# A change to a kernel

A Trainium2 kernel in Tile. Each change is traced through the code before it is run; then its result is given, and at the end why.

## The inputs

From the reference program:

~~~python
kernel_name = 'mk_seq_preln_d2_jaxref_r8_551a5b'
~~~

The reference program's inputs, by name, type and shape:

~~~text
L0_attn_x: float32 [4, 512, 128]
L0_attn_norm_m_w: float32 [128]
L0_attn_in_proj_w: float32 [512, 128]
L0_attn_conv_w: float32 [256, 1, 4]
L0_attn_conv_b: float32 [256]
L0_attn_x_proj_w: float32 [33, 256]
L0_attn_dt_w: float32 [256, 1]
L0_attn_dt_b: float32 [256]
L0_attn_A_log: float32 [256, 16]
L0_attn_D_skip: float32 [256]
L0_attn_out_proj_w: float32 [128, 256]
L0_attn_norm_attn_w: float32 [128]
L0_attn_q_w: float32 [128, 128]
L0_attn_k_w: float32 [64, 128]
L0_attn_v_w: float32 [64, 128]
L0_attn_o_w: float32 [128, 128]
L0_attn_norm_ffn_w: float32 [128]
L0_attn_gate_w: float32 [341, 128]
L0_attn_up_w: float32 [341, 128]
L0_attn_down_w: float32 [128, 341]
L0_ffn_W_fc: float32 [512, 128]
L0_ffn_ln_w: float32 [512]
L0_ffn_ln_b: float32 [512]
L0_ffn_W_proj: float32 [128, 512]
L1_attn_W_in: float32 [128, 512]
L1_attn_conv_w: float32 [4, 1, 256]
L1_attn_conv_b: float32 [256]
L1_attn_W_x: float32 [256, 96]
L1_attn_W_dt: float32 [64, 256]
L1_attn_b_dt: float32 [256]
L1_attn_A_log: float32 [256, 16]
L1_attn_D: float32 [256]
L1_attn_W_out: float32 [256, 128]
L1_ffn_router_w: float32 [128, 8]
L1_ffn_router_b: float32 [8]
L1_ffn_w1: float32 [8, 128, 1024]
L1_ffn_w2: float32 [8, 512, 128]
~~~

## The kernel

This version passes the check below.

~~~python
from contextlib import ExitStack
import concourse.bass as bass
import concourse.tile as tile
from concourse import mybir
from concourse._compat import with_exitstack
from concourse.masks import make_causal_mask, make_identity
F32 = mybir.dt.float32
I32 = mybir.dt.int32
BF16 = mybir.dt.bfloat16
U32 = mybir.dt.uint32
AF = mybir.ActivationFunctionType
ALU = mybir.AluOpType
AX = mybir.AxisListType
PSUM = bass.MemoryType.PSUM
DRAM = bass.MemoryType.DRAM
P = 128
B, T, D = 4, 512, 128
NT = T // P
INNER, NB = 256, 2
NS, KC = 16, 4
DTR1 = 64
HEADS, HD = 4, 32
FFN = 341
FCH = [(0, 128), (128, 128), (256, 85)]
HID, NHC = 512, 4
E, EF = 8, 512
NX = NT + E - 1
WX = 2 * EF + (EF // P) * D
NG = 2
SCALE = HD ** -0.5
NEG = -1e30
_WIDTHS = [
    ("norm_m", 1), ("norm_a", 1), ("norm_f", 1),
    ("cb0", NB), ("db0", NB), ("al0", NB * NS), ("ds0", NB),
    ("lnw", NHC), ("lnb", NHC),
    ("cb1", NB), ("db1", NB), ("al1", NB * NS), ("ds1", NB),
]
COLS, _at = {}, 0
for _n, _w in _WIDTHS:
    COLS[_n] = (_at, _w)
    _at += _w
NV = _at
class Net:
    def __init__(self, ctx, tc, a, out):
        self.tc, self.nc, self.a, self.out = tc, tc.nc, a, out
        pool = lambda name, bufs, **k: ctx.enter_context(tc.tile_pool(name=name, bufs=bufs, **k))
        self.const = pool("const", 1)
        self.tok = pool("tok", 2)
        self.feat = pool("feat", 2)
        self.scan = pool("scan", 2)
        self.small = pool("small", 2)
        self.p_mm = pool("p_mm", 3, space=PSUM)
        self.p_b = pool("p_b", 2, space=PSUM)
        self.p_y = pool("p_y", 1, space=PSUM)
        self.dram = pool("dram", 2, space=DRAM)
        self.x = [None] * B
    def c(self, name, shape, dtype=F32):
        return self.const.tile(shape, dtype, tag=name, name=name)
    def t4(self, name, bufs=None):
        return self.tok.tile([P, NT, D], F32, tag=name, name=name, bufs=bufs)
    def ft(self, name, shape, bufs=None, tag=None):
        return self.feat.tile(shape, F32, tag=tag or name, name=name, bufs=bufs)
    def big(self, name, shape):
        return self.ft(name, shape, tag="big")
    def mm(self, name):
        return self.p_mm.tile([P, T], F32, tag="mm", name=name)
    def mm4(self, name):
        return self.p_mm.tile([P, NT, D], F32, tag="mm", name=name)
    def sm(self, name, shape, bufs=None):
        return self.small.tile(shape, F32, tag=name, name=name, bufs=bufs)
    def vec(self, name):
        at, w = COLS[name]
        return self.vecs[:, at:at + w]
    def load(self, name, shape, view=None):
        t = self.c(f"w_{name}", shape)
        self.nc.sync.dma_start(out=t, in_=self.a[name] if view is None else view)
        return t
    def rows(self, name, chunks):
        w = self.a[name].shape[1]
        return self.load(name, [P, chunks, w], self.a[name].rearrange("(c p) n -> p c n", p=P))
    def setup(self):
        nc = self.nc
        self.load_x(0)
        self.vecs = self.load("vecs", [P, NV])
        self.taps, self.wz, self.step, self.wbc, self.neg_a = [], [], [], [], []
        self.projections(0, "in_proj_t", 1)
        self.ident = self.c("ident", [P, P])
        make_identity(nc, self.ident)
        self.causal = self.c("causal", [P, P])
        make_causal_mask(nc, self.causal, mask_val=NEG)
        self.nhalf = self.c("nhalf", [P, NT])
        nc.gpsimd.memset(self.nhalf, -0.5)
        self.ones = self.c("ones", [P, P])
        nc.gpsimd.memset(self.ones, 1.0)
        self.index = self.c("index", [P, NT, E])
        nc.gpsimd.iota(
            self.index, pattern=[[0, NT], [1, E]], base=-E, channel_multiplier=0,
            allow_small_or_imprecise_dtypes=True,
        )
        for layer in range(2):
            ex = self.c(f"expa{layer}", [P, NB * NS])
            nc.scalar.activation(ex, self.vec(f"al{layer}"), AF.Exp)
            na = self.c(f"nega{layer}", [P, NB * NS])
            nc.vector.tensor_scalar(na, ex, -1.0, None, ALU.mult)
            self.neg_a.append(na)
        pick = self.c("pick", [96, NS])
        nc.vector.tensor_tensor(pick, self.ident[:96, 0:NS], self.ident[:96, 32:32 + NS], ALU.add)
        nc.vector.tensor_tensor(pick, pick, self.ident[:96, 64:64 + NS], ALU.add)
        self.sel = self.c("sel", [96, NS, P], BF16)
        nc.vector.tensor_copy(self.sel, pick.unsqueeze(2).to_broadcast([96, NS, P]))
        self.xpad = []
        for k in range(2):
            t = self.c(f"xpad{k}", [P, KC - 1 + T])
            nc.gpsimd.memset(t[:, 0:KC - 1], 0.0)
            self.xpad.append(t)
        self.decay = []
        for k in range(3):
            t = self.c(f"decay{k}", [P, NG, T])
            nc.gpsimd.memset(t[:, :, 0:1], 0.0)
            self.decay.append(t)
        self.wout0 = self.rows("out_proj_t", NB)
        for b in range(1, B):
            self.load_x(b)
        self.wq = self.load("q_t", [D, D])
        self.wk = self.c("w_k_rep", [D, HEADS, HD])
        kt = self.a["k_t"]
        for h in range(HEADS):
            g = h // 2
            nc.sync.dma_start(out=self.wk[:, h, :], in_=kt[:, g * HD:(g + 1) * HD])
        self.wv = self.load("v_t", [D, 2 * HD])
        self.wo = self.load("o_t", [D, D])
        self.wg = self.load("gate_t", [D, FFN])
        self.wu = self.load("up_t", [D, FFN])
        self.wd = self.c("w_down", [P, len(FCH), D])
        for i, (f0, fn) in enumerate(FCH):
            nc.sync.dma_start(out=self.wd[:fn, i, :], in_=self.a["down_t"][f0:f0 + fn, :])
        raw = self.big("raw_fc", [D, HID])
        nc.sync.dma_start(out=raw, in_=self.a["fc_t"])
        self.wfc = self.ternary("fc", raw, [D, HID])
        raw = self.big("raw_pr", [P, NHC, D])
        nc.sync.dma_start(out=raw, in_=self.a["proj_t"].rearrange("(c p) n -> p c n", p=P))
        self.wpr = self.ternary("pr", raw, [P, NHC, D])
        self.projections(1, "win1", DTR1)
        self.wout1 = self.rows("wout1", NB)
        self.wr = self.load("router_w", [D, E])
        self.br = self.load("router_b", [P, E], self.a["router_b"].partition_broadcast(P))
        self.before = self.c("before", [P, P], BF16)
        nc.gpsimd.memset(self.before, 1.0)
        nc.gpsimd.affine_select(
            out=self.before, in_=self.before, pattern=[[1, P]], compare_op=ALU.is_gt,
            fill=0.0, base=0, channel_multiplier=-1,
        )
        self.ones_b = self.c("ones_b", [P, P], BF16)
        nc.gpsimd.memset(self.ones_b, 1.0)
        self.steps_k = self.c("steps_k", [P, E, NT])
        nc.gpsimd.iota(
            self.steps_k, pattern=[[0, E], [P, NT]], base=0, channel_multiplier=0,
            allow_small_or_imprecise_dtypes=True,
        )
        self.slot = self.c("slot", [P, NX, E])
        nc.gpsimd.iota(
            self.slot, pattern=[[1, NX], [0, E]], base=0, channel_multiplier=0,
            allow_small_or_imprecise_dtypes=True,
        )
        zero = self.big("zero", [P, NX, D])
        nc.gpsimd.memset(zero, 0.0)
        self.sorted = []
        for k in range(2):
            d = self.dram.tile([NX * P, D], F32, tag=f"sorted{k}", name=f"sorted{k}", bufs=1)
            nc.sync.dma_start(out=d.rearrange("(j p) d -> p j d", p=P), in_=zero)
            self.sorted.append(d)
    def projections(self, layer, win, dtr):
        nc = self.nc
        self.wz.append(self.load(f"z{layer}", [D, INNER], self.a[win][:, INNER:]))
        wx = self.ft("raw_in", [D, INNER], tag="pr", bufs=4)
        nc.sync.dma_start(out=wx, in_=self.a[win][:, :INNER])
        row = self.big("raw_cw", [P, KC, INNER])
        nc.sync.dma_start(
            out=row.rearrange("p k n -> p (k n)"), in_=self.a["cw_rows"][layer].partition_broadcast(P)
        )
        w = self.c(f"taps{layer}", [P, KC, INNER])
        nc.vector.tensor_tensor(w, row, wx.unsqueeze(1).to_broadcast([P, KC, INNER]), ALU.mult)
        self.taps.append(w)
        bc = self.ft("raw_bc", [P, NB, 2 * NS], tag="qT", bufs=1)
        nc.sync.dma_start(out=bc, in_=self.a[f"bc{layer}"].rearrange("(c p) n -> p c n", p=P))
        w = self.c(f"wbc{layer}", [P, NB, P])
        nc.gpsimd.memset(w, 0.0)
        for k in range(3):
            nc.gpsimd.tensor_copy(w[:, :, 32 * k:32 * k + NS], bc[:, :, 0:NS])
        nc.gpsimd.tensor_copy(w[:, :, 96:96 + NS], bc[:, :, NS:2 * NS])
        self.wbc.append(w)
        down = self.ft("raw_down", [DTR1, INNER], tag="pr", bufs=4)
        up = self.ft("raw_up", [DTR1, INNER], tag="pr", bufs=4)
        nc.sync.dma_start(out=down[:dtr], in_=self.a[f"down{layer}"])
        nc.sync.dma_start(out=up[:dtr], in_=self.a[f"up{layer}"])
        ps = self.mm("step_ps").rearrange("p (c n) -> p c n", c=NB)
        for c in range(NB):
            nc.tensor.matmul(
                ps[:, c, :], lhsT=down[:dtr, c * P:(c + 1) * P], rhs=up[:dtr], start=True, stop=True
            )
        w = self.c(f"step{layer}", [P, NB, INNER])
        nc.scalar.copy(w, ps)
        self.step.append(w)
    def ternary(self, name, raw, shape):
        nc = self.nc
        col = self.c(f"abs_{name}", [P, 1])
        nc.vector.tensor_reduce(
            col, raw, AX.X if len(shape) == 2 else AX.XY, ALU.add, apply_absolute_value=True
        )
        ps = self.mm(f"abs_ps_{name}")
        nc.tensor.matmul(ps[:, 0:1], lhsT=self.ones, rhs=col, start=True, stop=True)
        thr = self.c(f"thr_{name}", [P, 1])
        nc.vector.tensor_scalar(thr, ps[:, 0:1], 0.5 / (D * HID), 0.5e-6, ALU.mult, ALU.add)
        nthr = self.c(f"nthr_{name}", [P, 1])
        nc.vector.tensor_scalar(nthr, thr, -1.0, None, ALU.mult)
        low = self.big(f"low_{name}", shape)
        nc.vector.tensor_scalar(low, raw, nthr, None, ALU.is_lt)
        w = self.c(f"tern_{name}", shape)
        nc.vector.scalar_tensor_tensor(w, raw, thr, low, ALU.is_gt, ALU.subtract)
        return w
    def load_x(self, b):
        self.x[b] = self.tok.tile([P, NT, D], F32, tag="x", name=f"x_{b}", bufs=B)
        self.nc.sync.dma_start(out=self.x[b], in_=self.a["x"][b].rearrange("(t p) d -> p t d", p=P))
    def rstd(self, name, var, eps):
        nc = self.nc
        ve = self.sm("ve", [P, NT], bufs=4)
        nc.gpsimd.tensor_scalar(ve, var, eps, None, ALU.add)
        r = self.sm("r", [P, NT], bufs=4)
        nc.gpsimd.tensor_tensor(r, ve, self.nhalf, ALU.pow)
        return r
    def moments(self, name, parts):
        nc = self.nc
        mv = self.sm("mv", [P, NT, 2], bufs=4)
        for t, part in enumerate(parts):
            st = self.sm("st", [P, 6], bufs=4)
            nc.vector.bn_stats(st, part)
            nc.vector.bn_aggr(mv[:, t, :], st)
        return mv
    def layernorm(self, name, x):
        nc = self.nc
        mv = self.moments(name, [x[:, t, :] for t in range(NT)])
        r = self.rstd(name, mv[:, :, 1], 1e-5)
        y = self.t4("h", bufs=3) if name == "in" else self.t4("ln")
        for t in range(NT):
            nc.vector.tensor_scalar(
                y[:, t, :], x[:, t, :], mv[:, t, 0:1], r[:, t:t + 1], ALU.subtract, ALU.mult
            )
        return y
    def rmsnorm(self, name, x):
        nc = self.nc
        ss = self.sm("ss", [P, NT], bufs=4)
        y = self.t4("ln")
        for t in range(NT):
            nc.scalar.activation(y[:, t, :], x[:, t, :], AF.Square, scale=D ** -0.5, accum_out=ss[:, t:t + 1])
        r = self.rstd(name, ss, 1e-6)
        for t in range(NT):
            nc.vector.tensor_scalar(y[:, t, :], x[:, t, :], r[:, t:t + 1], None, ALU.mult)
        return y
    def transposed(self, x, scale=None, to=None):
        nc = self.nc
        ps = self.mm("tp")
        for t in range(NT):
            nc.tensor.transpose(ps[:, t * P:(t + 1) * P], x[:, t, :], self.ident)
        y = self.ft("xT", [P, T]) if to is None else to
        if scale is None:
            nc.scalar.copy(y, ps)
        else:
            nc.scalar.activation(y, ps, AF.Identity, scale=scale)
        return y
    def front(self, b, layer, x, scale=None):
        nc = self.nc
        cb, db = (self.vec(f"{n}{layer}") for n in ("cb", "db"))
        taps, wz, step = self.taps[layer], self.wz[layer], self.step[layer]
        self.fronts += 1
        xpad = self.xpad[self.fronts % 2]
        xT = self.transposed(x, scale, to=xpad[:, KC - 1:])
        yield
        xs = self.ft("xs", [P, NB, T])
        for c in range(NB):
            ps = self.mm("conv_ps")
            for k in range(KC):
                nc.tensor.matmul(
                    ps, lhsT=taps[:, k, c * P:(c + 1) * P], rhs=xpad[:, k:k + T],
                    start=(k == 0), stop=(k == KC - 1),
                )
            nc.scalar.activation(xs[:, c, :], ps, AF.Silu, bias=cb[:, c:c + 1])
            yield
        sz = self.ft("sz", [P, NB, T])
        for c in range(NB):
            ps = self.mm("z_ps")
            nc.tensor.matmul(
                ps, lhsT=wz[:, c * P:(c + 1) * P], rhs=xT, start=True, stop=True
            )
            nc.scalar.activation(sz[:, c, :], ps, AF.Silu)
        yield
        ps = self.mm("bc_ps")
        for c in range(NB):
            nc.tensor.matmul(
                ps, lhsT=self.wbc[layer][:, c, :], rhs=xs[:, c, :], start=(c == 0), stop=(c == NB - 1)
            )
        crow = self.ft("crow", [P, T], tag="f", bufs=5)
        nc.scalar.copy(crow[96:96 + NS, :], ps[96:96 + NS, :])
        cd = self.dram.tile([NS, T], F32, tag="cd", name="cd")
        nc.sync.dma_start(out=cd, in_=crow[96:96 + NS, :])
        parts = self.feat.tile([96, T], BF16, tag="parts", name="parts")
        rest = self.ft("rest", [96, T], tag="f", bufs=5)
        nc.scalar.copy(parts, ps[0:96, :])
        for lo, hi in ((32, 64), (64, 96)):
            nc.vector.tensor_tensor(rest[lo:hi, :], ps[lo:hi, :], parts[lo:hi, :], ALU.subtract)
            nc.vector.tensor_copy(parts[lo:hi, :], rest[lo:hi, :])
        nc.vector.tensor_tensor(parts[64:96, :], rest[64:96, :], parts[64:96, :], ALU.subtract)
        yield
        delta = self.ft("delta", [P, NB, T])
        du = self.ft("du", [P, NB, T])
        half = []
        for c in range(NB):
            v, e = self.ft("sp_v", [P, T], tag="f", bufs=5), self.ft("sp_e", [P, T], tag="f", bufs=5)
            ps = self.mm("dl_ps")
            for i in range(NB):
                nc.tensor.matmul(
                    ps, lhsT=step[:, i, c * P:(c + 1) * P], rhs=xs[:, i, :],
                    start=(i == 0), stop=(i == NB - 1),
                )
            nc.scalar.activation(v, ps, AF.Identity, bias=db[:, c:c + 1])
            nc.scalar.activation(e, ps, AF.Abs, bias=db[:, c:c + 1])
            half.append((v, e))
        yield
        for c, (v, e) in enumerate(half):
            nc.scalar.activation(e, e, AF.Exp, scale=-1.0)
        for c, (v, e) in enumerate(half):
            ln = self.ft("sp_l", [P, T], tag="f", bufs=5)
            nc.scalar.activation(ln, e, AF.Ln, bias=1.0)
            nc.vector.scalar_tensor_tensor(v, v, 0.0, e, ALU.max, ALU.add)
            nc.gpsimd.tensor_tensor(ln, ln, e, ALU.subtract)
            nc.vector.scalar_tensor_tensor(e, e, -0.5, e, ALU.mult, ALU.mult)
            nc.vector.scalar_tensor_tensor(ln, ln, 0.0, e, ALU.min, ALU.max)
            nc.gpsimd.tensor_tensor(delta[:, c, :], v, ln, ALU.add)
            nc.gpsimd.tensor_tensor(du[:, c, :], delta[:, c, :], xs[:, c, :], ALU.mult)
            yield
        self.m[b] = xs, sz, delta, du, parts, cd
    def scan_states(self, b, layer):
        nc = self.nc
        xs, sz, delta, du, parts, cd = self.m[b]
        ds, neg_a = self.vec(f"ds{layer}"), self.neg_a[layer]
        jobs = [(c, n) for c in range(NB) for n in range(0, NS, NG)]
        fed = {}
        def feed(k):
            c, n = jobs[k]
            b_n = self.p_b.tile([P, NG, T], F32, tag="b_n", name="b_n")
            for i in range(NG):
                nc.tensor.matmul(b_n[:, i, :], lhsT=self.sel[:, n + i, :], rhs=parts, start=True, stop=True)
            da = self.decay[k % 3]
            for i in range(NG):
                nc.scalar.activation(
                    da[:, i, 1:], delta[:, c, 1:], AF.Exp,
                    scale=neg_a[:, c * NS + n + i:c * NS + n + i + 1],
                )
            rep = self.scan.tile([P, NG, T], F32, tag="rep", name="rep", bufs=3)
            nc.sync.dma_start(
                out=rep.rearrange("p n t -> p (n t)"),
                in_=cd[n:n + NG, :].rearrange("n t -> (n t)").partition_broadcast(P),
            )
            fed[k] = b_n, da, rep
        def drain(k):
            c, n = jobs[k]
            if n == 0:
                y[c] = self.p_y.tile([P, T], F32, tag="y", name="y")
            hs = done[k]
            for i in range(NG):
                nc.tensor.matmul(
                    y[c], lhsT=self.ident, rhs=hs[:, i, :],
                    start=(n + i == 0), stop=(n + i == NS - 1),
                )
            if n + NG == NS:
                nc.vector.scalar_tensor_tensor(
                    xs[:, c, :], xs[:, c, :], ds[:, c:c + 1], y[c], ALU.mult, ALU.add
                )
        y, done = {}, {}
        feed(0)
        for k, (c, n) in enumerate(jobs):
            if k + 1 < len(jobs):
                feed(k + 1)
            b_n, da, rep = fed.pop(k)
            nc.vector.tensor_tensor(
                b_n, b_n, du[:, c, :].unsqueeze(1).to_broadcast([P, NG, T]), ALU.mult
            )
            hs = self.scan.tile([P, NG, T], F32, tag="hs", name="hs", bufs=4)
            nc.vector.tensor_tensor_scan(
                hs.rearrange("p n t -> p (n t)"), da.rearrange("p n t -> p (n t)"),
                b_n.rearrange("p n t -> p (n t)"), 0.0, ALU.mult, ALU.add,
            )
            nc.gpsimd.tensor_tensor(hs, hs, rep, ALU.mult)
            done[k] = hs
            if k >= 2:
                drain(k - 2)
            yield
        drain(len(jobs) - 2)
        drain(len(jobs) - 1)
    def back(self, b, layer):
        nc = self.nc
        xs, sz = self.m[b][:2]
        wout = self.wout0 if layer == 0 else self.wout1
        nc.gpsimd.tensor_tensor(xs, xs, sz, ALU.mult)
        po = self.mm4("out_ps")
        for t in range(NT):
            for c in range(NB):
                nc.tensor.matmul(
                    po[:, t, :], lhsT=xs[:, c, t * P:(t + 1) * P], rhs=wout[:, c, :],
                    start=(c == 0), stop=(c == NB - 1),
                )
        return po
    def front0(self, b):
        self.h[b] = self.layernorm("in", self.x[b])
        x = self.rmsnorm("m", self.h[b])
        yield
        yield from self.front(b, 0, x, self.vec("norm_m"))
    def scan0(self, b):
        yield from self.scan_states(b, 0)
    def back0(self, b):
        h = self.h[b]
        self.nc.vector.tensor_tensor(h, h, self.back(b, 0), ALU.add)
    def attention(self, b):
        nc = self.nc
        h = self.h[b]
        xT = self.transposed(self.rmsnorm("a", h), self.vec("norm_a"))
        qT = self.ft("qT", [P, T], bufs=1)
        ps = self.mm("q_ps")
        nc.tensor.matmul(ps, lhsT=self.wq, rhs=xT, start=True, stop=True)
        nc.scalar.mul(qT, ps, SCALE)
        kT = self.ft("kT", [P, T], bufs=1)
        ps = self.mm("k_ps")
        nc.tensor.matmul(ps, lhsT=self.wk.rearrange("p h d -> p (h d)"), rhs=xT, start=True, stop=True)
        nc.scalar.copy(kT, ps)
        v = self.ft("v", [P, NT, 2 * HD], bufs=1)
        ps = self.mm4("v_ps")
        for t in range(NT):
            nc.tensor.matmul(
                ps[:, t, :2 * HD], lhsT=xT[:, t * P:(t + 1) * P], rhs=self.wv, start=True, stop=True
            )
        nc.scalar.copy(v, ps[:, :, :2 * HD])
        yield
        oT = self.ft("oT", [P, T], bufs=1)
        for hd in range(HEADS):
            hp = slice(hd * HD, (hd + 1) * HD)
            probs = []
            for i in range(NT):
                nk = (i + 1) * P
                ps = self.mm("s_ps")
                nc.tensor.matmul(
                    ps[:, :nk], lhsT=qT[hp, i * P:nk], rhs=kT[hp, :nk], start=True, stop=True
                )
                nc.vector.tensor_tensor(ps[:, i * P:nk], ps[:, i * P:nk], self.causal, ALU.add)
                nm = self.sm("nm", [P, 1], bufs=4)
                nc.vector.tensor_reduce(nm, ps[:, :nk], AX.X, ALU.max, negate=True)
                pr = self.ft("pr", [P, T], bufs=4)
                s = self.sm("s", [P, 1], bufs=4)
                nc.scalar.activation(pr[:, :nk], ps[:, :nk], AF.Exp, bias=nm, accum_out=s)
                rs = self.sm("rs", [P, 1], bufs=4)
                nc.vector.reciprocal(rs, s)
                nc.vector.tensor_scalar(pr[:, :nk], pr[:, :nk], rs, None, ALU.mult)
                probs.append(pr)
                yield
            po = self.mm("o_ps")
            for j in range(NT):
                w = (NT - j) * P
                tp = self.mm("tp")
                for i in range(j, NT):
                    nc.tensor.transpose(
                        tp[:, (i - j) * P:(i - j + 1) * P], probs[i][:, j * P:(j + 1) * P], self.ident
                    )
                pT = self.ft("pT", [P, T])
                nc.scalar.copy(pT[:, :w], tp[:, :w])
                g = hd // 2
                nc.tensor.matmul(
                    po[hp, j * P:], lhsT=v[:, j, g * HD:(g + 1) * HD], rhs=pT[:, :w],
                    start=(j == 0), stop=(j == NT - 1),
                )
                yield
            nc.scalar.copy(oT[hp, :], po[hp, :])
        ps = self.mm4("oproj_ps")
        for t in range(NT):
            nc.tensor.matmul(
                ps[:, t, :], lhsT=oT[:, t * P:(t + 1) * P], rhs=self.wo, start=True, stop=True
            )
        nc.vector.tensor_tensor(h, h, ps, ALU.add)
        xT = self.transposed(self.rmsnorm("f", h), self.vec("norm_f"))
        hT = self.big("hT", [P, len(FCH), T])
        for i, (f0, fn) in enumerate(FCH):
            pg = self.mm("gate_ps")
            nc.tensor.matmul(pg[:fn, :], lhsT=self.wg[:, f0:f0 + fn], rhs=xT, start=True, stop=True)
            pu = self.mm("up_ps")
            nc.tensor.matmul(pu[:fn, :], lhsT=self.wu[:, f0:f0 + fn], rhs=xT, start=True, stop=True)
            sg = self.ft("sg", [P, T], tag="sa", bufs=3)
            nc.scalar.activation(sg[:fn, :], pg[:fn, :], AF.Silu)
            nc.vector.tensor_tensor(hT[:fn, i, :], sg[:fn, :], pu[:fn, :], ALU.mult)
        yield
        ps = self.mm4("down_ps")
        for t in range(NT):
            for i, (f0, fn) in enumerate(FCH):
                nc.tensor.matmul(
                    ps[:, t, :], lhsT=hT[:fn, i, t * P:(t + 1) * P], rhs=self.wd[:fn, i, :],
                    start=(i == 0), stop=(i == len(FCH) - 1),
                )
        nc.vector.tensor_tensor(h, h, ps, ALU.add)
        nc.gpsimd.tensor_tensor(self.x[b], self.x[b], h, ALU.add)
        yield
    def bitffn(self, b):
        nc = self.nc
        xT = self.transposed(self.layernorm("b", self.x[b]))
        g = self.big("gelu", [P, NT, HID])
        for t in range(NT):
            ps = self.mm("fc_ps")
            nc.tensor.matmul(ps, lhsT=xT[:, t * P:(t + 1) * P], rhs=self.wfc, start=True, stop=True)
            nc.scalar.activation(g[:, t, :], ps, AF.Gelu)
        yield
        mv = self.moments("h", [g[:, t, :] for t in range(NT)])
        r = self.rstd("h", mv[:, :, 1], 1e-5)
        for t in range(NT):
            nc.vector.tensor_scalar(
                g[:, t, :], g[:, t, :], mv[:, t, 0:1], r[:, t:t + 1], ALU.subtract, ALU.mult
            )
        gT = self.big("geluT", [P, NHC, T])
        lw, lb = self.vec("lnw"), self.vec("lnb")
        for c in range(NHC):
            tp = self.mm("tp")
            for t in range(NT):
                nc.tensor.transpose(tp[:, t * P:(t + 1) * P], g[:, t, c * P:(c + 1) * P], self.ident)
            nc.scalar.activation(
                gT[:, c, :], tp, AF.Identity, scale=lw[:, c:c + 1], bias=lb[:, c:c + 1]
            )
            yield
        ps = self.mm4("proj_ps")
        for t in range(NT):
            for c in range(NHC):
                nc.tensor.matmul(
                    ps[:, t, :], lhsT=gT[:, c, t * P:(t + 1) * P], rhs=self.wpr[:, c, :],
                    start=(c == 0), stop=(c == NHC - 1),
                )
        nc.vector.tensor_tensor(self.x[b], self.x[b], ps, ALU.add)
    def front1(self, b):
        x = self.layernorm("s", self.x[b])
        yield
        yield from self.front(b, 1, x)
    def scan1(self, b):
        yield from self.scan_states(b, 1)
    def back1(self, b):
        self.nc.vector.tensor_tensor(self.x[b], self.x[b], self.back(b, 1), ALU.add)
    def experts(self, b):
        nc = self.nc
        ln = self.layernorm("e", self.x[b])
        xT = self.transposed(ln)
        ps = self.mm4("router_ps")
        for t in range(NT):
            nc.tensor.matmul(
                ps[:, t, :E], lhsT=xT[:, t * P:(t + 1) * P], rhs=self.wr, start=True, stop=True
            )
        lg = self.sm("lg", [P, NT, E])
        nc.vector.tensor_tensor(lg, ps[:, :, :E], self.br.unsqueeze(1).to_broadcast([P, NT, E]), ALU.add)
        mx = self.sm("mx", [P, NT])
        nc.vector.tensor_reduce(mx, lg, AX.X, ALU.max)
        mxb = mx.unsqueeze(2).to_broadcast([P, NT, E])
        first = self.sm("first", [P, NT, E])
        nc.vector.tensor_tensor(first, lg, mxb, ALU.is_equal)
        nc.vector.tensor_tensor(first, first, self.index, ALU.mult)
        at = self.sm("at", [P, NT])
        nc.vector.tensor_reduce(at, first, AX.X, ALU.min)
        hot = self.sm("hot", [P, NT, E])
        nc.vector.tensor_tensor(hot, self.index, at.unsqueeze(2).to_broadcast([P, NT, E]), ALU.is_equal)
        nc.vector.tensor_tensor(lg, lg, mxb, ALU.subtract)
        nc.scalar.activation(lg, lg, AF.Exp)
        sum_e = self.sm("sum_e", [P, NT])
        nc.vector.tensor_reduce(sum_e, lg, AX.X, ALU.add)
        top = self.sm("top", [P, NT])
        nc.vector.reciprocal(top, sum_e)
        hb = self.small.tile([P, NT, E], BF16, tag="hot_b", name="hot_b")
        nc.vector.tensor_copy(hb, hot)
        rk = self.mm("rank_ps")[:, :NT * E].rearrange("p (t e) -> p t e", e=E)
        nc.tensor.matmul(rk, lhsT=self.before, rhs=hb, start=True, stop=False)
        for s in range(1, NT):
            nc.tensor.matmul(
                rk[:, s:, :], lhsT=self.ones_b, rhs=hb[:, :NT - s, :], start=False, stop=(s == NT - 1)
            )
        ct = self.mm("count_ps")[:, :E]
        for t in range(NT):
            nc.tensor.matmul(ct, lhsT=self.ones_b, rhs=hb[:, t, :], start=(t == 0), stop=(t == NT - 1))
        over = self.sm("over", [P, E, NT])
        nc.vector.tensor_tensor(over, ct.unsqueeze(2).to_broadcast([P, E, NT]), self.steps_k, ALU.is_gt)
        tiles = self.sm("tiles", [P, E])
        nc.vector.tensor_reduce(tiles, over, AX.X, ALU.add)
        end = self.sm("end", [P, E])
        nc.vector.tensor_tensor_scan(end, self.ones[:, :E], tiles, 0.0, ALU.mult, ALU.add)
        base = self.sm("base", [P, E])
        nc.vector.tensor_tensor(base, end, tiles, ALU.subtract)
        nc.vector.tensor_scalar(base, base, float(P), None, ALU.mult)
        at = self.sm("slot_of", [P, NT, E])
        nc.vector.tensor_tensor(at, base.unsqueeze(1).to_broadcast([P, NT, E]), rk, ALU.add)
        nc.vector.tensor_tensor(at, at, hot, ALU.mult)
        pos = self.sm("pos", [P, NT])
        nc.vector.tensor_reduce(pos, at, AX.X, ALU.add)
        posi = self.small.tile([P, NT], I32, tag="pos_i", name="pos_i")
        nc.vector.tensor_copy(posi, pos)
        past = self.sm("past", [P, NX, E])
        nc.vector.tensor_tensor(past, end.unsqueeze(1).to_broadcast([P, NX, E]), self.slot, ALU.is_le)
        own = self.sm("own", [P, NX])
        nc.vector.tensor_reduce(own, past, AX.X, ALU.add)
        nc.vector.tensor_scalar(own, own, float(E - 1), None, ALU.min)
        owni = self.small.tile([P, NX], I32, tag="own_i", name="own_i")
        nc.vector.tensor_copy(owni, own)
        srt = self.sorted[b % 2]
        for t in range(NT):
            nc.gpsimd.indirect_dma_start(
                out=srt, out_offset=bass.IndirectOffsetOnAxis(ap=posi[:, t:t + 1].bitcast(U32), axis=0),
                in_=ln[:, t, :], in_offset=None,
            )
        yield
        xg = self.big("xg", [P, NX, D])
        nc.sync.dma_start(out=xg, in_=srt.rearrange("(j p) d -> p j d", p=P))
        back = self.dram.tile([NX * P, D], F32, tag="back", name="back")
        for j in range(NX):
            e = nc.sync.value_load(owni[0:1, j:j + 1], min_val=0, max_val=E - 1)
            w = self.ft("w_x", [P, WX])
            nc.sync.dma_start(out=w, in_=self.a["wx_rows"][bass.ds(e, 1)].rearrange("o p n -> (o p) n"))
            tp = self.mm("tp")
            nc.tensor.transpose(tp[:, :P], xg[:, j, :], self.ident)
            xj = self.ft("xj", [P, P])
            nc.scalar.copy(xj, tp[:, :P])
            pa, pg = self.mm4("a_ps"), self.mm4("g_ps")
            for f in range(EF // P):
                nc.tensor.matmul(
                    pa[:, f, :], lhsT=w[:, f * P:(f + 1) * P], rhs=xj, start=True, stop=True
                )
            for f in range(EF // P):
                nc.tensor.matmul(
                    pg[:, f, :], lhsT=w[:, EF + f * P:EF + (f + 1) * P], rhs=xj, start=True, stop=True
                )
            sa = self.ft("sa", [P, EF // P, P], bufs=3)
            nc.scalar.activation(sa, pa, AF.Silu)
            nc.vector.tensor_tensor(sa, sa, pg, ALU.mult)
            ps = self.mm("w2_ps")
            for f in range(EF // P):
                nc.tensor.matmul(
                    ps[:, :D], lhsT=sa[:, f, :], rhs=w[:, 2 * EF + f * D:2 * EF + (f + 1) * D],
                    start=(f == 0), stop=(f == EF // P - 1),
                )
            yj = self.ft("yj", [P, D])
            nc.scalar.copy(yj, ps[:, :D])
            nc.sync.dma_start(out=back[j * P:(j + 1) * P, :], in_=yj)
            yield
        acc = self.t4("acc", bufs=1)
        for t in range(NT):
            nc.gpsimd.indirect_dma_start(
                out=acc[:, t, :], out_offset=None, in_=back,
                in_offset=bass.IndirectOffsetOnAxis(ap=posi[:, t:t + 1].bitcast(U32), axis=0),
            )
        nc.gpsimd.tensor_tensor(acc, acc, top.unsqueeze(2).to_broadcast([P, NT, D]), ALU.mult)
        nc.gpsimd.tensor_tensor(acc, acc, self.x[b], ALU.add)
        self.store(b, acc)
    def store(self, b, t):
        self.nc.sync.dma_start(out=self.out[b].rearrange("(t p) d -> p t d", p=P), in_=t)
    def dense(self, b):
        yield from self.attention(b)
        yield from self.bitffn(b)
    def run(self):
        self.h, self.m, self.fronts = [None] * B, [None] * B, 0
        self.setup()
        for _ in self.front0(0):
            pass
        order = [(0, 0), (0, 1), (0, 2), (1, 0), (0, 3), (1, 1), (1, 2), (1, 3)]
        scans, fronts = (self.scan0, self.scan1), (self.front0, self.front1)
        backs, after = (self.back0, self.back1), (self.dense, self.experts)
        for i, (layer, b) in enumerate(order):
            stages = [scans[layer](b)]
            if i > 0:
                l, r = order[i - 1]
                backs[l](r)
                stages.append(after[l](r))
            if i + 1 < len(order):
                l, r = order[i + 1]
                stages.append(fronts[l](r))
            together(*stages)
        self.back1(order[-1][1])
        together(self.experts(order[-1][1]))
def steps(g):
    return {"scan0": 17, "scan1": 17, "front0": 9, "front1": 9, "dense": 39, "experts": 13}[g.__name__]
def together(*stages):
    stages = [g for g in stages if g is not None]
    done = [0] * len(stages)
    while stages:
        i = min(range(len(stages)), key=lambda i: (done[i] + 0.5) / steps(stages[i]))
        done[i] += 1
        if next(stages[i], stages) is stages:
            del stages[i], done[i]
@with_exitstack
def tile_net(ctx: ExitStack, tc: tile.TileContext, a, out):
    Net(ctx, tc, a, out).run()
def _layout(i):
    import numpy as np
    g = {k: np.asarray(v) for k, v in i.items()}
    l0, f0, l1, f1 = "L0_attn_", "L0_ffn_", "L1_attn_", "L1_ffn_"
    def col(v):
        v = v.reshape(-1, P, *v.shape[1:])
        return np.swapaxes(v, 0, 1).reshape(P, -1)
    vecs = {
        "norm_m": col(g[l0 + "norm_m_w"]), "norm_a": col(g[l0 + "norm_attn_w"]),
        "norm_f": col(g[l0 + "norm_ffn_w"]),
        "cb0": col(g[l0 + "conv_b"]), "db0": col(g[l0 + "dt_b"]), "al0": col(g[l0 + "A_log"]),
        "ds0": col(g[l0 + "D_skip"]), "lnw": col(g[f0 + "ln_w"]), "lnb": col(g[f0 + "ln_b"]),
        "cb1": col(g[l1 + "conv_b"]),
        "db1": col(g[l1 + "b_dt"]), "al1": col(g[l1 + "A_log"]), "ds1": col(g[l1 + "D"]),
    }
    a = {
        "x": g[l0 + "x"],
        "vecs": np.concatenate([vecs[n] for n, _ in _WIDTHS], axis=1),
        "in_proj_t": g[l0 + "in_proj_w"].T, "bc0": g[l0 + "x_proj_w"][:2 * NS].T,
        "down0": g[l0 + "x_proj_w"][2 * NS:], "up0": g[l0 + "dt_w"].T, "out_proj_t": g[l0 + "out_proj_w"].T,
        "q_t": g[l0 + "q_w"].T, "k_t": g[l0 + "k_w"].T, "v_t": g[l0 + "v_w"].T,
        "o_t": g[l0 + "o_w"].T, "gate_t": g[l0 + "gate_w"].T, "up_t": g[l0 + "up_w"].T,
        "down_t": g[l0 + "down_w"].T, "fc_t": g[f0 + "W_fc"].T, "proj_t": g[f0 + "W_proj"].T,
        "win1": g[l1 + "W_in"], "bc1": g[l1 + "W_x"][:, DTR1:],
        "down1": g[l1 + "W_x"][:, :DTR1].T, "up1": g[l1 + "W_dt"],
        "wout1": g[l1 + "W_out"], "router_w": g[f1 + "router_w"], "router_b": g[f1 + "router_b"],
        "cw_rows": np.stack([g[l0 + "conv_w"][:, 0, :].T.reshape(-1), g[l1 + "conv_w"].reshape(-1)]),
        "wx_rows": np.concatenate(
            [g[f1 + "w1"], g[f1 + "w2"].reshape(E, EF // P, P, D).swapaxes(1, 2).reshape(E, P, -1)], axis=2
        ),
    }
    return {k: np.ascontiguousarray(v) for k, v in a.items()}
def kernel(**inputs):
    import concourse.bacc as bacc
    from concourse.bass_utils import run_bass_kernel_spmd
    nc = bacc.Bacc("TRN2", target_bir_lowering=False, num_devices=1)
    arrays = {f"in_{k}": v for k, v in _layout(inputs).items()}
    a = {
        k[3:]: nc.dram_tensor(k, v.shape, mybir.dt.from_np(v.dtype), kind="ExternalInput").ap()
        for k, v in arrays.items()
    }
    out = nc.dram_tensor("out", (B, T, D), F32, kind="ExternalOutput").ap()
    with tile.TileContext(nc) as tc:
        tile_net(tc, a, out)
    r = run_bass_kernel_spmd(nc, [arrays], core_ids=[0])
    return r.results[0]["out"]
~~~

## The check

Each version is built for the chip and then run in the instruction-level simulator with its race detector on. The run must end, and the outputs must be finite and agree with the reference within bounds. A version can fail by a data race, a semaphore race, a deadlock, NaN or inf, wrong values, a read of memory that it has not written, or a refusal by the build. The simulator fills memory that was never written with NaN and refuses most reads of bytes that still belong to an earlier tile. Tile gives a tile its slot at its first write; tiles of one tag take their slots in the order in which the code first writes them, while other ready work may be reordered; a deadlock over slots is found when the kernel is built. The race detector takes semaphore waits and drains, with what follows from them, as order. Queue order serves between TensorE's matmuls and transposes, except in the row-tile case below; on another engine it does not order a compute instruction's write after an earlier compute instruction's read, whatever the distance. It also counts as data races, when nothing orders them, two engines on one PSUM bank and 32-partition quadrant, reads included; two matmuls from different row tiles of one tiling mode into one bank and quadrant; and two Pool instructions in which different Q7 cores both read or both write the same 16 partitions, the cores being counted from each operand's start partition. A wait on an engine's compute instruction covers its earlier compute instructions. Most reads of SBUF or PSUM bytes last written under another tensor's name are refused, padding included.

## Change 1, to the kernel above

~~~diff
--- before.py
+++ after.py
@@ -1,4 +1,4 @@
-from contextlib import ExitStack
+from contextlib import ExitStack, nullcontext
 import concourse.bass as bass
 import concourse.tile as tile
 from concourse import mybir
@@ -62,6 +62,8 @@
         return self.feat.tile(shape, F32, tag=tag or name, name=name, bufs=bufs)
     def big(self, name, shape):
         return self.ft(name, shape, tag="big")
+    def behind(self, ins):
+        return nullcontext() if ins is None else self.tc.issue_after(ins.ins)
     def mm(self, name):
         return self.p_mm.tile([P, T], F32, tag="mm", name=name)
     def mm4(self, name):
@@ -98,10 +100,9 @@
             allow_small_or_imprecise_dtypes=True,
         )
         for layer in range(2):
-            ex = self.c(f"expa{layer}", [P, NB * NS])
-            nc.scalar.activation(ex, self.vec(f"al{layer}"), AF.Exp)
             na = self.c(f"nega{layer}", [P, NB * NS])
-            nc.vector.tensor_scalar(na, ex, -1.0, None, ALU.mult)
+            nc.scalar.activation(na, self.vec(f"al{layer}"), AF.Exp)
+            nc.vector.tensor_scalar(na, na, -1.0, None, ALU.mult)
             self.neg_a.append(na)
         pick = self.c("pick", [96, NS])
         nc.vector.tensor_tensor(pick, self.ident[:96, 0:NS], self.ident[:96, 32:32 + NS], ALU.add)
@@ -240,7 +241,7 @@
         nc = self.nc
         mv = self.moments(name, [x[:, t, :] for t in range(NT)])
         r = self.rstd(name, mv[:, :, 1], 1e-5)
-        y = self.t4("h", bufs=3) if name == "in" else self.t4("ln")
+        y = self.t4("h", bufs=4) if name == "in" else self.t4("ln")
         for t in range(NT):
             nc.vector.tensor_scalar(
                 y[:, t, :], x[:, t, :], mv[:, t, 0:1], r[:, t:t + 1], ALU.subtract, ALU.mult
@@ -271,8 +272,8 @@
         nc = self.nc
         cb, db = (self.vec(f"{n}{layer}") for n in ("cb", "db"))
         taps, wz, step = self.taps[layer], self.wz[layer], self.step[layer]
+        xpad = self.xpad[self.fronts % 2]
         self.fronts += 1
-        xpad = self.xpad[self.fronts % 2]
         xT = self.transposed(x, scale, to=xpad[:, KC - 1:])
         yield
         xs = self.ft("xs", [P, NB, T])
@@ -410,7 +411,8 @@
                 )
         return po
     def front0(self, b):
-        self.h[b] = self.layernorm("in", self.x[b])
+        with self.behind(self.backs.get(self.fronts - 2)):
+            self.h[b] = self.layernorm("in", self.x[b])
         x = self.rmsnorm("m", self.h[b])
         yield
         yield from self.front(b, 0, x, self.vec("norm_m"))
@@ -418,11 +420,13 @@
         yield from self.scan_states(b, 0)
     def back0(self, b):
         h = self.h[b]
-        self.nc.vector.tensor_tensor(h, h, self.back(b, 0), ALU.add)
+        self.backs[len(self.backs)] = self.nc.vector.tensor_tensor(h, h, self.back(b, 0), ALU.add)
     def attention(self, b):
         nc = self.nc
         h = self.h[b]
-        xT = self.transposed(self.rmsnorm("a", h), self.vec("norm_a"))
+        with self.behind(self.last_head):
+            x = self.rmsnorm("a", h)
+        xT = self.transposed(x, self.vec("norm_a"))
         qT = self.ft("qT", [P, T], bufs=1)
         ps = self.mm("q_ps")
         nc.tensor.matmul(ps, lhsT=self.wq, rhs=xT, start=True, stop=True)
@@ -439,16 +443,18 @@
             )
         nc.scalar.copy(v, ps[:, :, :2 * HD])
         yield
-        oT = self.ft("oT", [P, T], bufs=1)
+        oT = qT
+        turned = [None] * NT
         for hd in range(HEADS):
             hp = slice(hd * HD, (hd + 1) * HD)
             probs = []
             for i in range(NT):
                 nk = (i + 1) * P
                 ps = self.mm("s_ps")
-                nc.tensor.matmul(
-                    ps[:, :nk], lhsT=qT[hp, i * P:nk], rhs=kT[hp, :nk], start=True, stop=True
-                )
+                with self.behind(turned[i]):
+                    nc.tensor.matmul(
+                        ps[:, :nk], lhsT=qT[hp, i * P:nk], rhs=kT[hp, :nk], start=True, stop=True
+                    )
                 nc.vector.tensor_tensor(ps[:, i * P:nk], ps[:, i * P:nk], self.causal, ALU.add)
                 nm = self.sm("nm", [P, 1], bufs=4)
                 nc.vector.tensor_reduce(nm, ps[:, :nk], AX.X, ALU.max, negate=True)
@@ -465,7 +471,7 @@
                 w = (NT - j) * P
                 tp = self.mm("tp")
                 for i in range(j, NT):
-                    nc.tensor.transpose(
+                    turned[j] = nc.tensor.transpose(
                         tp[:, (i - j) * P:(i - j + 1) * P], probs[i][:, j * P:(j + 1) * P], self.ident
                     )
                 pT = self.ft("pT", [P, T])
@@ -476,13 +482,16 @@
                     start=(j == 0), stop=(j == NT - 1),
                 )
                 yield
-            nc.scalar.copy(oT[hp, :], po[hp, :])
+            self.last_head = nc.scalar.copy(oT[hp, :], po[hp, :])
         ps = self.mm4("oproj_ps")
         for t in range(NT):
             nc.tensor.matmul(
                 ps[:, t, :], lhsT=oT[:, t * P:(t + 1) * P], rhs=self.wo, start=True, stop=True
             )
         nc.vector.tensor_tensor(h, h, ps, ALU.add)
+    def ffn(self, b):
+        nc = self.nc
+        h = self.h[b]
         xT = self.transposed(self.rmsnorm("f", h), self.vec("norm_f"))
         hT = self.big("hT", [P, len(FCH), T])
         for i, (f0, fn) in enumerate(FCH):
@@ -490,7 +499,7 @@
             nc.tensor.matmul(pg[:fn, :], lhsT=self.wg[:, f0:f0 + fn], rhs=xT, start=True, stop=True)
             pu = self.mm("up_ps")
             nc.tensor.matmul(pu[:fn, :], lhsT=self.wu[:, f0:f0 + fn], rhs=xT, start=True, stop=True)
-            sg = self.ft("sg", [P, T], tag="sa", bufs=3)
+            sg = self.ft("sg", [P, T], bufs=1)
             nc.scalar.activation(sg[:fn, :], pg[:fn, :], AF.Silu)
             nc.vector.tensor_tensor(hT[:fn, i, :], sg[:fn, :], pu[:fn, :], ALU.mult)
         yield
@@ -538,13 +547,15 @@
                 )
         nc.vector.tensor_tensor(self.x[b], self.x[b], ps, ALU.add)
     def front1(self, b):
-        x = self.layernorm("s", self.x[b])
+        with self.behind(self.backs.get(self.fronts - 2)):
+            x = self.layernorm("s", self.x[b])
         yield
         yield from self.front(b, 1, x)
     def scan1(self, b):
         yield from self.scan_states(b, 1)
     def back1(self, b):
-        self.nc.vector.tensor_tensor(self.x[b], self.x[b], self.back(b, 1), ALU.add)
+        x = self.x[b]
+        self.backs[len(self.backs)] = self.nc.vector.tensor_tensor(x, x, self.back(b, 1), ALU.add)
     def experts(self, b):
         nc = self.nc
         ln = self.layernorm("e", self.x[b])
@@ -613,29 +624,19 @@
                 in_=ln[:, t, :], in_offset=None,
             )
         yield
-        xg = self.big("xg", [P, NX, D])
-        nc.sync.dma_start(out=xg, in_=srt.rearrange("(j p) d -> p j d", p=P))
         back = self.dram.tile([NX * P, D], F32, tag="back", name="back")
-        for j in range(NX):
+        def load(j):
+            xg = self.ft("xg", [P, D], bufs=2)
+            nc.sync.dma_start(out=xg, in_=srt[j * P:(j + 1) * P, :])
             e = nc.sync.value_load(owni[0:1, j:j + 1], min_val=0, max_val=E - 1)
-            w = self.ft("w_x", [P, WX])
+            w = self.ft("w_x", [P, WX], bufs=2)
             nc.sync.dma_start(out=w, in_=self.a["wx_rows"][bass.ds(e, 1)].rearrange("o p n -> (o p) n"))
             tp = self.mm("tp")
-            nc.tensor.transpose(tp[:, :P], xg[:, j, :], self.ident)
+            nc.tensor.transpose(tp[:, :P], xg, self.ident)
             xj = self.ft("xj", [P, P])
             nc.scalar.copy(xj, tp[:, :P])
-            pa, pg = self.mm4("a_ps"), self.mm4("g_ps")
-            for f in range(EF // P):
-                nc.tensor.matmul(
-                    pa[:, f, :], lhsT=w[:, f * P:(f + 1) * P], rhs=xj, start=True, stop=True
-                )
-            for f in range(EF // P):
-                nc.tensor.matmul(
-                    pg[:, f, :], lhsT=w[:, EF + f * P:EF + (f + 1) * P], rhs=xj, start=True, stop=True
-                )
-            sa = self.ft("sa", [P, EF // P, P], bufs=3)
-            nc.scalar.activation(sa, pa, AF.Silu)
-            nc.vector.tensor_tensor(sa, sa, pg, ALU.mult)
+            return w, xj
+        def down(j, w, sa):
             ps = self.mm("w2_ps")
             for f in range(EF // P):
                 nc.tensor.matmul(
@@ -645,7 +646,29 @@
             yj = self.ft("yj", [P, D])
             nc.scalar.copy(yj, ps[:, :D])
             nc.sync.dma_start(out=back[j * P:(j + 1) * P, :], in_=yj)
+        ahead, last = load(0), None
+        for j in range(NX):
+            w, xj = ahead
+            pa = self.mm4("a_ps")
+            for f in range(EF // P):
+                nc.tensor.matmul(
+                    pa[:, f, :], lhsT=w[:, f * P:(f + 1) * P], rhs=xj, start=True, stop=True
+                )
+            sa = self.ft("sa", [P, EF // P, P], bufs=2)
+            nc.scalar.activation(sa, pa, AF.Silu)
+            pg = self.mm4("g_ps")
+            for f in range(EF // P):
+                nc.tensor.matmul(
+                    pg[:, f, :], lhsT=w[:, EF + f * P:EF + (f + 1) * P], rhs=xj, start=True, stop=True
+                )
+            nc.vector.tensor_tensor(sa, sa, pg, ALU.mult)
+            if last is not None:
+                down(j - 1, *last)
+            last = w, sa
+            if j + 1 < NX:
+                ahead = load(j + 1)
             yield
+        down(NX - 1, *last)
         acc = self.t4("acc", bufs=1)
         for t in range(NT):
             nc.gpsimd.indirect_dma_start(
@@ -657,39 +680,42 @@
         self.store(b, acc)
     def store(self, b, t):
         self.nc.sync.dma_start(out=self.out[b].rearrange("(t p) d -> p t d", p=P), in_=t)
+    def first(self, b):
+        self.back0(b)
+        yield from self.attention(b)
     def dense(self, b):
-        yield from self.attention(b)
+        yield from self.ffn(b)
         yield from self.bitffn(b)
+    def second(self, b):
+        self.back1(b)
+        yield from self.experts(b)
     def run(self):
-        self.h, self.m, self.fronts = [None] * B, [None] * B, 0
+        self.h, self.m = [None] * B, [None] * B
+        self.fronts, self.backs, self.last_head = 0, {}, None
         self.setup()
         for _ in self.front0(0):
             pass
-        order = [(0, 0), (0, 1), (0, 2), (1, 0), (0, 3), (1, 1), (1, 2), (1, 3)]
-        scans, fronts = (self.scan0, self.scan1), (self.front0, self.front1)
-        backs, after = (self.back0, self.back1), (self.dense, self.experts)
-        for i, (layer, b) in enumerate(order):
-            stages = [scans[layer](b)]
-            if i > 0:
-                l, r = order[i - 1]
-                backs[l](r)
-                stages.append(after[l](r))
-            if i + 1 < len(order):
-                l, r = order[i + 1]
-                stages.append(fronts[l](r))
-            together(*stages)
-        self.back1(order[-1][1])
-        together(self.experts(order[-1][1]))
+        stages = []
+        for b in range(B):
+            stages += [(b, 1.0, self.scan0(b)), (B + b, 1.0, self.scan1(b))]
+            if b > 0:
+                stages.append((b - 1, 0.95, self.front0(b)))
+            stages.append((b + 1, 0.95, self.first(b)))
+            stages.append((b + 2, 0.95, self.dense(b)))
+            stages.append((b + 3, 0.95, self.front1(b)))
+            stages.append((b + B + 1, 1.0, self.second(b)))
+        issue(stages)
 def steps(g):
-    return {"scan0": 17, "scan1": 17, "front0": 9, "front1": 9, "dense": 39, "experts": 13}[g.__name__]
-def together(*stages):
-    stages = [g for g in stages if g is not None]
-    done = [0] * len(stages)
-    while stages:
-        i = min(range(len(stages)), key=lambda i: (done[i] + 0.5) / steps(stages[i]))
-        done[i] += 1
-        if next(stages[i], stages) is stages:
-            del stages[i], done[i]
+    return {
+        "scan0": 17, "scan1": 17, "front0": 9, "front1": 9, "first": 34, "dense": 8, "second": 13,
+    }[g.__name__]
+def issue(stages):
+    due = [[at, long / steps(g), g] for at, long, g in stages]
+    while due:
+        s = min(due, key=lambda s: s[0])
+        s[0] += s[1]
+        if next(s[2], s) is s:
+            due.remove(s)
 @with_exitstack
 def tile_net(ctx: ExitStack, tc: tile.TileContext, a, out):
     Net(ctx, tc, a, out).run()
~~~

### Trace

1. Inventory, in diff order.
   - Imports gain `nullcontext`; `behind` wraps `tc.issue_after(ins.ins)`.
   - `setup`: `expa` tiles go; Exp writes `nega`, then it is negated in place.
   - `layernorm`: tag `h` goes from 3 to 4 slots.
   - `front`: `xpad` index is taken before the increment.
   - `front0`, `front1`, `attention` and the score matmul: traced inside `behind`.
   - `back0`, `back1`: record their VectorE add in `self.backs`.
   - `attention`: `oT = qT`; `ffn` is split out; `sg` has its own tag, one slot.
   - `experts`: `xg` per tile (2 slots), software pipeline with `load`/`down`, `sa` 2 slots.
   - `run`/`issue`: due-time interleaving replaces `together`.

2. In-place `na`: ScalarE writes all 32 columns, VectorE reads and rewrites the same tile. The access history carries the read-after-write, and the later Exp scale reads follow the second write. `from contextlib import ExitStack, nullcontext` supplies the new name.

3. `xpad`: `front` k now uses k % 2 instead of (k+1) % 2. Still alternating, and both pads have their first three columns zeroed. Nothing else depends on which pad is first.

4. Are the due times sound? Scan k is due at k with 17 calls: the 17th, holding the last drains, comes at k+16/17 = k+0.94. Back k is the first call of `first` or `second` at k+1, so `y[c]` has been folded into `xs`. Front k begins at k-1 with step 0.95/9. It yields 9 times (1 + 1 + 2 + 1 + 1 + 1 + 2), so `self.m[b] = ...` runs in a tenth call at k-0.05, before scan k at k. The count 9 in `steps` is the yields, one less than the calls, and 0.95 absorbs it.

5. `first`: 1 + 4·8 = 33 yields, 34 calls, the last at b+1+33·0.95/34 = b+1.92; `dense(b)` starts at b+2. `dense`: 2 + 1 + 4 = 7 yields, the eighth call at b+2.83 adds the projection; `front1(b)` starts at b+3. `second`: 1 + 11 = 12 yields, 13 calls, b+5 to b+5.92. Every producer is traced before its consumer.

6. Ties go to the earlier list entry. `front0(2)` and `first(0)` are both due at 1: `first(0)` is in group 0 and runs first, so `backs.get(0)` exists. `front1(0)` and `first(2)` are both due at 3: `front1(0)` runs first, `backs.get(2)` is None, and `nullcontext` is used. Does losing that edge matter for `xs`? `xs` is first written in the third call, at 3.21, after `first(2)` was traced at 3. Only a scheduling hint is absent.

7. Can an `issue_after` edge close a cycle? Each edge goes from an instruction being traced to one already traced, on that one's engine: VectorE for `backs`, ScalarE for `last_head`, TensorE for `turned`. All point back in code order. Is a needed semaphore replaced by a NoSync edge? `front0(2)` normalises x[2] into h[2] behind an add on h[0]; `front1(2)` reads x[2] behind an add on x[0]; rmsnorm "a" reads another batch's `h` than the copy wrote. The score matmul and the transposes share no result. No data pair is covered by these edges alone.

8. Deadlock over slots: in code order, are there ever more live tiles of a tag than slots, with the new one included?
   - `mm` (3): `po` lives across yields of `first(b+1)`. Meanwhile `dense(b)` holds one at a time, since its `pg` and `pu` are read before `first(b+1)` starts: two. Fronts, backs and `tp` add at most one or two inside one step. `experts` holds rk and ct, later `pa`, then `pg`; no attention is left then (`first(3)` ends at 4.92, `second(0)` starts at 5).
   - `ln` (2): a front's `x` lives over one yield, others are consumed in their step: two.
   - `big` (2): `hT` alone, then `gelu` and `geluT`; only one `dense` at a time.
   - `xs`, `sz` (2): front k writes while k-1 is live; back k-2 was traced at k-1. `delta`, `du`, `parts`: scan k-2 ended before k-1.
   - `sg` (1): read by the multiply before the next chunk's Silu. `qT`, `kT`, `v` (1): consumed by b+1.92, next written at b+2.

   With first writes per tag in code order, the earliest pending instruction can always get its slot.

9. The expert pipeline by hand. j=0: `load(0)` gave w0, xj0; sa0 is written; no down; `load(1)` writes w1. j=1: sa1 in the second slot with sa0 live; `down(0)` reads w0, sa0; then `load(2)` takes w0's slot. j=5: sa5, `down(4)`, `load(6)`. j=10: sa10, `down(9)`, no load; after the loop `down(10)`. `back` gets all 11 row blocks before the gathers. `pg` is multiplied into `sa` after Silu wrote it.

10. `srt[j * P:(j + 1) * P, :]` overlaps the scatters, whose output is the whole `srt`; the DRAM tile's history orders each slice read after them. Unscattered rows hold the zeros written in setup or old rows in the same tensor, so they are finite and initialised.

11. `oT = qT`: the copy of head hd writes partitions 32hd..32hd+31 after all four scores of that head read them. Later heads read other partitions. ScalarE writing after TensorE reads crosses engines, and Tile orders it from the tile's history. The output projection reads all 128 partitions, each overwritten by a head. Name and bytes stay one tensor.

12. Row tiles: scores of different heads sit in different row tiles and may reuse a bank. Slot release requires the DVE and ACT readers of the earlier scores, hence a semaphore, not queue order. `po` has K=128 and its start clears only its own bank and quadrant.

13. Space, near the limit. Per partition, padded to 32 bytes:
   - const 52,516 + 252 padding = 52,768.
   - tok: 8,192 + 8,192 + 4,096 + 2,048 = 22,528.
   - feat: `big` 16,384, `pr` 8,192, `qT`/`kT`/`v` 5,120, `xT` 4,096, `xs`/`sz`/`delta`/`du` 32,768, `f` 10,240, `parts` 2,048, `pT` 4,096, `sg` 2,048, `sa` 4,096, `xg` 1,024, `w_x` 12,288, `xj`/`yj` 2,048 = 104,448.
   - scan 28,672; small 3,968.

   Total 212,384. The Trainium skill's SBUF page leaves about 208 KiB. That fits by a few hundred bytes; a builder's own constants, if any, are not printed. The growth is +2,048 (h) +2,048 (sg) +1,024 (xg) -2,048 (oT) -2,048 (sa) -256 (expa) = 768. PSUM is 3 + 4 + 1 = 8 banks, unchanged.

14. Weighing: no ordering, value or slot fault follows from the printed lines. The riskiest new access is the copy into `oT[hp, :]` over live `qT`, closed by `hp` being that head's partitions only and by Tile's tracked write-after-read. Residual risks are the margin of a few hundred bytes and the unseen `.ins` argument of `issue_after`. The forecast is that the version should pass.

Verdict before the run: it passes the check (chance of passing: 84 in 100).

### Result

The version passed the check. It also gave the right result on a Trainium2 chip.

## Why change 1 passed

A near version deadlocked:

~~~text
DeadlockException: Deadlock detected!
Tile qT_1261 (needed by I-1264, InstActivation from kernel.py::433) is waiting for a slot of tag 'qT' (without tag= or offset=, a tile's tag is its name) of pool 'feat' (bufs=1); all of that tag's slots are held by qT_714.
Tile kT_1265 (needed by I-1268, InstTensorCopy from kernel.py::437) is waiting for a slot of tag 'kT' (without tag= or offset=, a tile's tag is its name) of pool 'feat' (bufs=1); all of that tag's slots are held by kT_718.
Tile s_ps_1330 (needed by I-1331, InstMatmult from kernel.py::455) is waiting for a slot of tag 'mm' of pool 'p_mm' (bufs=3); all of that tag's slots are held by k_ps_1266, q_ps_1262, v_ps_1270.
[cut]
~~~

From that version to this one:

~~~diff
--- before.py
+++ after.py
@@ -490,4 +490,7 @@
             )
         nc.vector.tensor_tensor(h, h, ps, ALU.add)
+    def ffn(self, b):
+        nc = self.nc
+        h = self.h[b]
         xT = self.transposed(self.rmsnorm("f", h), self.vec("norm_f"))
         hT = self.big("hT", [P, len(FCH), T])
@@ -678,10 +681,10 @@
     def store(self, b, t):
         self.nc.sync.dma_start(out=self.out[b].rearrange("(t p) d -> p t d", p=P), in_=t)
-    def dense(self, b):
-        yield from self.attention(b)
-        yield from self.bitffn(b)
     def first(self, b):
         self.back0(b)
-        yield from self.dense(b)
+        yield from self.attention(b)
+    def dense(self, b):
+        yield from self.ffn(b)
+        yield from self.bitffn(b)
     def second(self, b):
         self.back1(b)
@@ -698,5 +701,6 @@
             if b > 0:
                 stages.append((b - 1, 0.95, self.front0(b)))
-            stages.append((b + 1, 1.95, self.first(b)))
+            stages.append((b + 1, 0.95, self.first(b)))
+            stages.append((b + 2, 0.95, self.dense(b)))
             stages.append((b + 3, 0.95, self.front1(b)))
             stages.append((b + B + 1, 1.0, self.second(b)))
@@ -704,5 +708,5 @@
 def steps(g):
     return {
-        "scan0": 17, "scan1": 17, "front0": 9, "front1": 9, "first": 39, "second": 13,
+        "scan0": 17, "scan1": 17, "front0": 9, "front1": 9, "first": 34, "dense": 8, "second": 13,
     }[g.__name__]
 def issue(stages):
~~~

The easiest place to break was the one-slot attention buffers. `qT` and `kT` are `bufs=1`, and `oT = qT` keeps `qT` live until the output projection.

In the near version `first(b)` also ran the feed-forward parts, over length 1.95 with 39 steps, or 0.05 per call. The projection is the call of index 33, at b+2.65, while `first(b+1)` started at b+2. So the next batch's `q_ps`, `k_ps` and `v_ps` were traced while the older attention still had scores to trace.

The message shows the ring. `qT_1261` waits for `qT_714`, and `kT_1265` for `kT_718`. The older tiles can be released only after the remaining old scores. `s_ps_1330`, likely one of those, waits for `mm`, whose three slots `k_ps_1266`, `q_ps_1262` and `v_ps_1270` hold. Two of these are drained by the waiting copies; `v_ps` likely waits on `v` too, but the rest is cut.

Here `first` stops after `attention`: 34 calls over 0.95, the last at b+1.92, before `stages.append((b + 1, 0.95, self.first(b)))` starts the next batch at its own due time of b+2. `dense` follows as its own stage. The rule, from the task and the message: tiles of one tag take slots in code order, so a one-slot tile's last use should be traced before its successor's first write; otherwise the successor waits, and a ring such as the one over `mm` can close.

The trace in hindsight. Steps 5 and 8 decided it: `qT`, `kT`, `v` "consumed by b+1.92, next written at b+2" recounts exactly (33·0.95/34 = 0.92) and is the condition that the near version broke. The other call counts and the 212,384-byte total recount correctly.

Step 7 is false in "reads another batch's `h` than the copy wrote": the recorded copy writes `oT[hp, :]`, not `h`. Its conclusion, that no data pair rests on that edge, stands.

The pass settles the doubts of step 14: the total fits, and `issue_after` takes the `.ins` argument. The chip run gave the right result as well.

To carry over. When generator stages are interleaved by due times, compute when each one-slot tile's last use is traced and check that the next instance of that stage starts later, particularly where an alias such as `oT = qT` lengthens the tile's life.
